# Fixing the matrix engine's issue order in the batch loop, and ordering the first softmax behind the value evacuation

A Trainium2 kernel in Tile, reviewed for correctness before it was run.

## The reference

~~~python
import numpy as np
import jax
import jax.numpy as jnp
def _softmax(x, axis=-1):
    return jax.nn.softmax(x, axis=axis)
def _gelu(x):
    return jax.nn.gelu(x, approximate=True)
def _silu(x):
    return jax.nn.silu(x)
def _sigmoid(x):
    return jax.nn.sigmoid(x)
def _layernorm(x, axis=-1, eps=1e-05):
    m = jnp.mean(x, axis=axis, keepdims=True)
    v = jnp.var(x, axis=axis, keepdims=True)
    return (x - m) / jnp.sqrt(v + eps)
def _scatter_add(tgt, idx, src, axis=0):
    return tgt.at[idx].add(src)
def _segment_sum(src, seg, n):
    return jax.ops.segment_sum(src, seg, n)
kernel_name = 'mk_xattn_seq_d1_seqx_r2_59d396'
def setup_inputs(seed: int=0):
    np.random.seed(seed)
    _w = jnp.asarray
    def _rec_inputs():
        import jax
        import jax.numpy as jnp
        _rk = jax.random.key(seed)
        x = -0.0001548 + 1 * jax.random.normal(jax.random.fold_in(_rk, 1), (16, 100, 640), jnp.float32)
        _lenS = 100 - jax.random.randint(jax.random.fold_in(_rk, 7), (16,), 0, max(1, 100 // 4) + 1, jnp.int32)
        _lenS2 = 722 - jax.random.randint(jax.random.fold_in(_rk, 8), (16,), 0, max(1, 722 // 4) + 1, jnp.int32)
        _ctx_768P = jax.random.normal(jax.random.fold_in(_rk, 11), (16, 16, 384), jnp.float32)
        _ctx_768c = jax.random.dirichlet(jax.random.fold_in(_rk, 511), 0.3 * jnp.ones((16,), jnp.float32), (16, 722))
        _ctx_768t = jnp.einsum('bsk,bkd->bsd', _ctx_768c, _ctx_768P)
        _ctx_768t = _ctx_768t * jax.lax.rsqrt(jnp.mean(jnp.square(_ctx_768t)) + 1e-12) * 0.953939
        ctx_768 = 0.00141353 + 0.998943 * (_ctx_768t + 0.3 * jax.random.normal(jax.random.fold_in(_rk, 611), (16, 722, 384), jnp.float32))
        return (x, ctx_768)
    x, ctx_768 = _rec_inputs()
    def _L0_xattn_setup():
        import jax, jax.numpy as jnp
        import numpy as np
        HEADS = 8
        NUM_TOKENS = 4
        CROSS_ATTENTION_DIM = 384
        def _mha(q, k, v, heads=HEADS):
            B, Sq, H = q.shape
            Sk = k.shape[1]
            d = H // heads
            qh = q.reshape(B, Sq, heads, d).transpose(0, 2, 1, 3)
            kh = k.reshape(B, Sk, heads, d).transpose(0, 2, 1, 3)
            vh = v.reshape(B, Sk, heads, d).transpose(0, 2, 1, 3)
            scores = jnp.einsum('bhqd,bhkd->bhqk', qh, kh) * jnp.asarray(d, q.dtype) ** (-0.5)
            probs = jax.nn.softmax(scores, axis=-1)
            out = jnp.einsum('bhqk,bhkd->bhqd', probs, vh)
            return out.transpose(0, 2, 1, 3).reshape(B, Sq, H)
        key = jax.random.key(seed)
        ks = jax.random.split(key, 10)
        B, S, H, CAD, T = (4, 512, 640, CROSS_ATTENTION_DIM, NUM_TOKENS)
        sc = 0.02
        return {'hidden_states': jax.random.normal(ks[0], (B, S, H), jnp.float32), 'encoder_hidden_states': jax.random.normal(ks[1], (B, 77 + T, CAD), jnp.float32), 'Wq': jax.random.normal(ks[2], (H, H), jnp.float32) * sc, 'Wk': jax.random.normal(ks[3], (CAD, H), jnp.float32) * sc, 'Wv': jax.random.normal(ks[4], (CAD, H), jnp.float32) * sc, 'Wq_ca': jax.random.normal(ks[5], (T, H), jnp.float32) * sc, 'Wk_ca': jax.random.normal(ks[6], (CAD, H), jnp.float32) * sc, 'Wv_ca': jax.random.normal(ks[7], (CAD, H), jnp.float32) * sc, 'Wout': jax.random.normal(ks[8], (H, H), jnp.float32) * sc, 'b_out': jnp.zeros((H,), jnp.float32)}
    _L0_xattn_all = _L0_xattn_setup()
    _L0_xattn_in = {k: v for k, v in _L0_xattn_all.items() if k in ('Wq', 'Wk', 'Wv', 'Wq_ca', 'Wk_ca', 'Wv_ca', 'Wout', 'b_out')}
    del _L0_xattn_all
    return {'x': x, 'ctx_768': ctx_768, 'L0_xattn_Wq': _L0_xattn_in['Wq'], 'L0_xattn_Wk': _L0_xattn_in['Wk'], 'L0_xattn_Wv': _L0_xattn_in['Wv'], 'L0_xattn_Wq_ca': _L0_xattn_in['Wq_ca'], 'L0_xattn_Wk_ca': _L0_xattn_in['Wk_ca'], 'L0_xattn_Wv_ca': _L0_xattn_in['Wv_ca'], 'L0_xattn_Wout': _L0_xattn_in['Wout'], 'L0_xattn_b_out': _L0_xattn_in['b_out']}
def reference(x, ctx_768, L0_xattn_Wq, L0_xattn_Wk, L0_xattn_Wv, L0_xattn_Wq_ca, L0_xattn_Wk_ca, L0_xattn_Wv_ca, L0_xattn_Wout, L0_xattn_b_out):
    import jax
    import jax.numpy as jnp
    def _L0_xattn_ref(hidden_states, encoder_hidden_states, Wq, Wk, Wv, Wq_ca, Wk_ca, Wv_ca, Wout, b_out):
        import jax, jax.numpy as jnp
        import numpy as np
        HEADS = 8
        NUM_TOKENS = 4
        CROSS_ATTENTION_DIM = 384
        def _mha(q, k, v, heads=HEADS):
            B, Sq, H = q.shape
            Sk = k.shape[1]
            d = H // heads
            qh = q.reshape(B, Sq, heads, d).transpose(0, 2, 1, 3)
            kh = k.reshape(B, Sk, heads, d).transpose(0, 2, 1, 3)
            vh = v.reshape(B, Sk, heads, d).transpose(0, 2, 1, 3)
            scores = jnp.einsum('bhqd,bhkd->bhqk', qh, kh) * jnp.asarray(d, q.dtype) ** (-0.5)
            probs = jax.nn.softmax(scores, axis=-1)
            out = jnp.einsum('bhqk,bhkd->bhqd', probs, vh)
            return out.transpose(0, 2, 1, 3).reshape(B, Sq, H)
        residual = hidden_states
        unet_size = residual.shape[1]
        end_pos = encoder_hidden_states.shape[1] - NUM_TOKENS
        enc = encoder_hidden_states[:, :end_pos, :]
        ca = encoder_hidden_states[:, end_pos:, :]
        query = hidden_states @ Wq
        keyt = enc @ Wk
        valt = enc @ Wv
        hs = _mha(query, keyt, valt)
        ca_q1 = jnp.einsum('btc,th->bch', ca, Wq_ca)
        indices = np.linspace(0, CROSS_ATTENTION_DIM - 1, unet_size).astype(np.int64)
        ca_q1 = ca_q1[:, indices, :]
        ca_hs1 = _mha(ca_q1, residual, residual)
        ca_q2 = ca_hs1 @ Wq
        ca_k2 = ca @ Wk_ca
        ca_v2 = ca @ Wv_ca
        ca_hs2 = _mha(ca_q2, ca_k2, ca_v2)
        out = hs + ca_hs2
        out = out @ Wout + b_out
        out = out + residual
        return out
    x = _L0_xattn_ref(x, ctx_768, L0_xattn_Wq, L0_xattn_Wk, L0_xattn_Wv, L0_xattn_Wq_ca, L0_xattn_Wk_ca, L0_xattn_Wv_ca, L0_xattn_Wout, L0_xattn_b_out)
    return x
_drawn_inputs = setup_inputs
def setup_inputs(seed=0):
    import zlib
    import numpy as np
    out = dict(_drawn_inputs(seed))
    spreads = {'L0_xattn_b_out': (0.0, 0.1)}
    factors = {'L0_xattn_Wq': 8.0, 'L0_xattn_Wk': 8.0, 'L0_xattn_Wq_ca': 8.0, 'L0_xattn_Wk_ca': 8.0}
    for name, (base, spread) in spreads.items():
        noise = np.random.default_rng([zlib.crc32(name.encode()), seed]).standard_normal(out[name].shape)
        drawn = base * np.exp(spread * noise) if base else spread * noise
        out[name] = jnp.asarray(drawn.astype(out[name].dtype))
    for name, factor in factors.items():
        out[name] = (out[name] * factor).astype(out[name].dtype)
    return out
~~~

## The kernel before

This version passed the check below.

~~~python
from contextlib import ExitStack, nullcontext
import concourse.bass as bass
import concourse.tile as tile
from concourse import mybir
from concourse.masks import make_identity
from concourse._compat import with_exitstack
F32 = mybir.dt.float32
AF = mybir.ActivationFunctionType
ALU = mybir.AluOpType
AX = mybir.AxisListType
PSUM = bass.MemoryType.PSUM
B, S, H = 16, 100, 640
NH, D = 8, 80
CAD, T = 384, 4
SK = 722 - T
P = 128
HC = H // P
CC = CAD // P
KH = SK // 2
KC = [(u + k, min(P, KH - k)) for u in (0, KH) for k in range(0, KH, P)]
NP = len(KC) // 2
ROWS = NH * S
NB = ROWS // 32
OC = [(r, min(P, (B - 1) * S - r)) for r in range(0, (B - 1) * S, P)] + [((B - 1) * S, S)]
HT = NH * T
QC = [(0, 64), (64, S)]
QZ = [(0, 32), (32, 64), (64, 96), (96, S)]
SCALE = float(D) ** -0.5
LOW = -3.0e38
HEADS = [range(c * P // D, ((c + 1) * P - 1) // D + 1) for c in range(HC)]
NHC = max(len(r) for r in HEADS)
PIECES = []
for h in range(NH):
    lo = h * D
    while lo < (h + 1) * D:
        c = lo // P
        hi = min((h + 1) * D, (c + 1) * P)
        PIECES.append((h, c, lo - h * D, lo - c * P, hi - lo))
        lo = hi
GROUPS = [
    (0, [-1, 0, 1]),
    (2, [1, 2, 3, -1]),
    (4, [3, -1, 4]),
    (5, [-1, 4, 5, 6]),
    (8, [6, 7, -1]),
]
NG = 4
RG = 4
def packed(w, c):
    if c < 4:
        lo = (c // 2) * D + 32 * (c % 2)
        return w.rearrange("(r k) n -> r k n", r=RG)[:, lo : lo + 32]
    return w.rearrange("(h k) n -> h k n", h=NH)[:, 64:]
S1, S2, S4 = range(3)
T1, T2, T4 = range(3)
@with_exitstack
def kernel_body(
    ctx: ExitStack,
    tc: tile.TileContext,
    x: bass.AP,
    xt: bass.AP,
    enct: bass.AP,
    cat: bass.AP,
    cas: bass.AP,
    wq: bass.AP,
    wqt: bass.AP,
    wkt: bass.AP,
    wv: bass.AP,
    wqcat: bass.AP,
    wkca: bass.AP,
    wvca: bass.AP,
    wout: bass.AP,
    bout: bass.AP,
    out: bass.AP,
):
    nc = tc.nc
    const = ctx.enter_context(tc.tile_pool(name="const", bufs=1))
    inp = ctx.enter_context(tc.tile_pool(name="inp", bufs=2))
    qpool = ctx.enter_context(tc.tile_pool(name="qpool", bufs=1))
    main = ctx.enter_context(tc.tile_pool(name="main", bufs=1))
    small = ctx.enter_context(tc.tile_pool(name="small", bufs=1))
    dram = ctx.enter_context(
        tc.tile_pool(name="dram", bufs=1, space=bass.MemoryType.DRAM)
    )
    ps4 = ctx.enter_context(tc.tile_pool(name="ps4", bufs=1, space=PSUM))
    ps1 = ctx.enter_context(tc.tile_pool(name="ps1", bufs=4, space=PSUM))
    def psum4(name):
        return ps4.tile([P, RG, 512], F32, tag="ps4", name=name)
    def psum1(name):
        return ps1.tile([P, 512], F32, tag="ps1", name=name)
    def wide(name):
        return main.tile([P, ROWS], F32, tag="wide", name=name, bufs=3)
    def scores_tile(name):
        return main.tile([P, ROWS], F32, tag="st", name=name, bufs=len(KC))
    def hs_tile(name):
        return main.tile([P, H], F32, tag="hs", name=name)
    def hsT_tile(name):
        return main.tile([P, HC, P], F32, tag="hsT", name=name, bufs=2)
    def xn_tile(name):
        return main.tile([P, H], F32, tag="xn", name=name, bufs=3)
    def vb_tile(name):
        return main.tile([P, T, H], F32, tag="vb", name=name)
    def load_x(p):
        xT = inp.tile([P, 2, HC, S], F32, tag="xT", name=f"xT_{p}")
        nc.sync.dma_start(
            out=xT, in_=xt[2 * p : 2 * p + 2].rearrange("b p c s -> p b c s")
        )
        return xT
    def enc_tile(name):
        enc = inp.tile([P, CC * SK + 3 * KH], F32, tag="enc", name=name)
        return (
            enc[:, : CC * SK].rearrange("p (c k) -> p c k", c=CC),
            enc[:, CC * SK :].rearrange("p (j k) -> p j k", j=3),
        )
    def load_enc(b):
        enc = enc_tile(f"enc_{b}")
        nc.sync.dma_start(out=enc[0], in_=enct[b])
        return enc
    def in_order(dma):
        tc.keep_in_program_order(dma)
    wv_sb = const.tile([P, CC, H], F32, name="wv_sb")
    wq_sb = const.tile([P, HC, H], F32, name="wq_sb")
    wk_sb = const.tile([P, CC, H], F32, name="wk_sb")
    kT = const.tile([P, HC, SK], F32, name="kT")
    wout_sb = const.tile([P, HC, H], F32, name="wout_sb")
    bias = const.tile([P, H], F32, name="bias")
    wv2 = const.tile([P, 3, H // 2], F32, name="wv2")
    wk2 = const.tile([P, 3, 2, P], F32, name="wk2")
    wk4 = const.tile([P, P], F32, name="wk4")
    wvca_sb = enc_tile("wvca")[0][:, :, :H]
    enc = enc_tile("enc_0")
    for c in range(CC):
        in_order(nc.sync.dma_start(out=enc[0][:, c, :P], in_=enct[0][:, c, :P]))
        for cols in [slice(0, H // 2), slice(H // 2, H)] if c == 0 else [slice(0, H)]:
            nc.scalar.dma_start(
                out=wv_sb[:, c, cols], in_=wv[c * P : (c + 1) * P, cols]
            )
    for lo, hi in [(P, KH), (KH, SK)]:
        in_order(nc.sync.dma_start(out=enc[0][:, :, lo:hi], in_=enct[0][:, :, lo:hi]))
    tokens = vb_tile("tokens")
    cat_sb = tokens[:, CC, : CC * B * T].rearrange("p (c n) -> p c n", c=CC)
    wkca_sb = tokens[:, :CC, :]
    in_order(nc.sync.dma_start(out=cat_sb, in_=cat.rearrange("p c b t -> p c (b t)")))
    in_order(nc.sync.dma_start(out=wkca_sb, in_=wkca.rearrange("(c p) n -> p c n", p=P)))
    wqt_sb = wout_sb
    in_order(nc.sync.dma_start(out=wqt_sb, in_=wqt.rearrange("(c p) r -> p c r", p=P)))
    xT = inp.tile([P, 2, HC, S], F32, tag="xT", name="xT_0")
    in_order(nc.sync.dma_start(out=xT, in_=xt[0:2].rearrange("b p c s -> p b c s")))
    for c in range(HC):
        in_order(nc.sync.dma_start(out=kT[:, c, :CAD], in_=packed(wkt, c)))
    wq_in = [scores_tile(f"wq_{c}")[:, :H] for c in range(HC)]
    for c in range(HC):
        in_order(nc.sync.dma_start(out=wq_in[c], in_=wq[c * P : (c + 1) * P]))
    in_order(nc.sync.dma_start(out=wvca_sb, in_=wvca.rearrange("(c p) n -> p c n", p=P)))
    vs = []
    for i in range(NP):
        v = const.tile([KC[i][1], 4, NH // 2, D + 1], F32, name=f"v_{i}")
        nc.gpsimd.memset(v[:, :, :, D : D + 1], 1.0)
        vs.append(v)
    def block(i, g):
        return vs[i % NP][:, 2 * (i // NP) + g]
    m2 = const.tile([P, HC, NG, HT], F32, name="m2")
    nc.gpsimd.memset(m2, 0.0)
    for h, c, r, s, k in PIECES:
        nc.gpsimd.dma_start(
            out=m2[s : s + k, c, GROUPS[c][1].index(-1), h * T : (h + 1) * T],
            in_=wqcat[h * D + r : h * D + r + k, :],
        )
    hmask = const.tile([P, HC, NHC], F32, name="hmask")
    nc.gpsimd.memset(hmask, 1.0)
    for c in range(HC):
        first = c * P - HEADS[c][0] * D
        nc.gpsimd.affine_select(
            out=hmask[:, c], in_=hmask[:, c], compare_op=ALU.is_ge, fill=0.0,
            base=first, pattern=[[-D, NHC]], channel_multiplier=1,
        )
        nc.gpsimd.affine_select(
            out=hmask[:, c], in_=hmask[:, c], compare_op=ALU.is_ge, fill=0.0,
            base=D - 1 - first, pattern=[[D, NHC]], channel_multiplier=-1,
        )
    ident = const.tile([P, P], F32, name="ident")
    make_identity(nc, ident)
    qmask = const.tile([P, 2], F32, name="qmask")
    m = const.tile([P, HC, B, HT], F32, name="m")
    e1 = const.tile([P, ROWS], F32, name="e1")
    nc.gpsimd.memset(e1[96:, :], LOW)
    ys = []
    for j in range(2):
        y = const.tile([S, NH, HT + 1], F32, name=f"y_{j}")
        nc.gpsimd.memset(y[:, :, HT:], 1.0)
        ys.append(y)
    def first_values(i, enc, engines):
        k, n = KC[i]
        for g, engine in enumerate(engines):
            v_ps = psum1(f"v_ps_0_{i}_{g}")
            for c in range(CC):
                nc.tensor.matmul(
                    v_ps[:n, : H // 2],
                    enc[0][:, c, k : k + n],
                    wv_sb[:, c, g * (H // 2) : (g + 1) * (H // 2)],
                    start=(c == 0),
                    stop=(c == CC - 1),
                )
            engine(
                block(i, g)[:, :, :D],
                v_ps[:n, : H // 2].rearrange("p (h d) -> p h d", d=D),
            )
    class Blocks:
        def __init__(self, name, a, w, to, view, swap):
            self.name, self.a, self.w, self.to, self.view = name, a, w, to, view
            self.swap = swap
        def sum(self, j, *products, first=False, last=False):
            bank = self.banks[j]
            for i, (a, w) in enumerate(products):
                a, w = self.a[a], self.w[w]
                left, right = (w, a) if self.swap else (a, w)
                nc.tensor.matmul(
                    bank[: left.shape[1], : right.shape[1]],
                    left,
                    right,
                    start=(first and i == 0),
                    stop=(last and i == len(products) - 1),
                    skip_group_check=True,
                )
            return self.view(bank)
        def first_half(self, room=None):
            self.banks = (
                [room[:, j] for j in range(4)]
                if room is not None
                else [psum1(f"{self.name}_ps_{j}") for j in range(4)]
            )
            c11, c12, c21, c22 = self.to
            m = self.sum(0, ("11", "11"), first=True)
            self.copies = [nc.scalar.copy(c22, m)]
            m = self.sum(3, ("S2", "T2"), first=True)
            nc.vector.tensor_tensor(c21, m, c22, ALU.add)
            m = self.sum(1, ("S1", "T1"), first=True)
            nc.vector.tensor_tensor(c22, m, c22, ALU.add)
            m = self.sum(2, ("S3", "T3"), first=True)
            nc.vector.tensor_tensor(c22, m, c22, ALU.add)
        def second_half(self):
            c11, c12, c21, c22 = self.to
            m = self.sum(0, ("12", "21"), ("31", "31"), last=True)
            self.copies.append(nc.scalar.copy(c11, m))
            m = self.sum(1, ("S4", "22"), ("31", "32"), last=True)
            nc.vector.tensor_tensor(c12, m, c21, ALU.add)
            m = self.sum(2, ("22", "T4"), ("32", "31"), last=True)
            nc.vector.tensor_tensor(c21, m, c21, ALU.add)
            m = self.sum(3, ("32", "32"), last=True)
            nc.vector.tensor_tensor(c22, m, c22, ALU.add)
    def sums(to, raw):
        (a11, a12), (a21, a22) = raw
        for out, left, right, op in (
            (to[S1], a21, a22, ALU.add),
            (to[S2], to[S1], a11, ALU.subtract),
            (a21, a11, a21, ALU.subtract),
            (to[S4], a12, to[S2], ALU.subtract),
        ):
            nc.gpsimd.tensor_tensor(out, left, right, op)
    def weight_sums(to, raw):
        (w11, w12), (w21, w22) = raw
        for out, left, right, op in (
            (to[T1], w12, w11, ALU.subtract),
            (to[T2], w22, to[T1], ALU.subtract),
            (w12, w22, w12, ALU.subtract),
            (to[T4], w21, to[T2], ALU.subtract),
        ):
            nc.gpsimd.tensor_tensor(out, left, right, op)
    def enc_sums(enc):
        raw, to = enc
        sums(
            [to[:, j] for j in range(3)],
            [[raw[:, c, u * KH : (u + 1) * KH] for c in range(2)] for u in range(2)],
        )
    def a_blocks(enc, k, n):
        raw, to = enc
        half = lambda c, u: raw[:, c, u * KH + k : u * KH + k + n]
        blocks = {j: to[:, i, k : k + n] for j, i in (("S1", S1), ("S2", S2), ("S4", S4))}
        blocks |= {"11": half(0, 0), "12": half(1, 0), "S3": half(0, 1), "22": half(1, 1)}
        return blocks | {"31": half(2, 0), "32": half(2, 1)}
    def w_blocks(raw, to):
        blocks = {"T1": to(T1), "T2": to(T2), "T3": raw(0, 1), "T4": to(T4)}
        return blocks | {
            f"{c + 1}{u + 1}": raw(c, u) for c in range(CC) for u in range(2)
        }
    wv_blocks = w_blocks(
        lambda c, u: wv_sb[:, c, u * (H // 2) : (u + 1) * (H // 2)],
        lambda j: wv2[:, j],
    )
    wk_blocks = [
        w_blocks(
            lambda c, u: wk_sb[:, c, (2 * i + u) * P : (2 * i + u + 1) * P],
            lambda j: wk2[:, j, i],
        )
        for i in range(2)
    ]
    def values(b, i, enc):
        k, n = KC[i]
        return Blocks(
            f"v_{b}_{i}",
            a_blocks(enc, k, n),
            wv_blocks,
            [vs[i][:, j, :, :D] for j in range(4)],
            lambda m: m[:n, : H // 2].rearrange("p (h d) -> p h d", d=D),
            False,
        )
    def queries_tiles(p):
        return [
            qpool.tile([P, n, 2, 2 * S], F32, tag=tag, name=f"{tag}_{p}")
            for tag, n in (("qp", 2), ("qz", 1))
        ]
    def queries(p, xT, tiles, n):
        qp, qz = tiles
        q_ps = psum1(f"q_ps_{p}_{n}")
        for c in range(HC):
            nc.tensor.matmul(
                q_ps[:, : 2 * S].rearrange("p (j s) -> p j s", j=2),
                wq_sb[:, c, n * P : (n + 1) * P],
                xT[:, :, c, :],
                start=(c == 0),
                stop=(c == HC - 1),
            )
        if n < 4:
            nc.scalar.copy(qp[:, n // 2, n % 2], q_ps[:, : 2 * S])
        else:
            for u in range(2):
                nc.scalar.mul(
                    qz[:, 0, :, u * S : (u + 1) * S],
                    q_ps[:, : 2 * S].rearrange("p (j s) -> p j s", j=2),
                    qmask[:, u : u + 1],
                )
    def keys1(b, n, products):
        copies = []
        for g in range(2):
            k_ps = psum1(f"kT_ps_{b}_{n}_{g}")
            for c, (w, a) in enumerate(products[g]):
                nc.tensor.matmul(
                    k_ps[:, :KH], w, a, start=(c == 0), stop=(c == CC - 1)
                )
            copies.append(nc.scalar.copy(kT[:, n, g * KH : (g + 1) * KH], k_ps[:, :KH]))
        return copies
    def first_keys(enc):
        for n in range(HC):
            keys1(
                0,
                n,
                [
                    [
                        (wk_sb[:, c, n * P : (n + 1) * P], enc[0][:, c, k : k + KH])
                        for c in range(CC)
                    ]
                    for k in (0, KH)
                ],
            )
    def last_keys(b, enc):
        a = a_blocks(enc, 0, KH)
        w1, w2, w3 = (wk_sb[:, c, 4 * P :] for c in range(CC))
        return keys1(
            b,
            4,
            [
                [(w1, a["11"]), (w2, a["12"]), (w3, a["31"])],
                [(w1, a["S1"]), (wk4, a["22"]), (w3, a["32"])],
            ],
        )
    def key_blocks(b, i, enc):
        return Blocks(
            f"k_{b}_{i}",
            a_blocks(enc, 0, KH),
            wk_blocks[i],
            [kT[:, 2 * i + u, k : k + KH] for k in (0, KH) for u in range(2)],
            lambda m: m[:, :KH],
            True,
        )
    def scores(b, g, tiles):
        qp, qz = tiles
        s_ps = psum4(f"s_ps_{b}_{g}")
        for a in range(2):
            k, n = KC[2 * g + a]
            for c in range(HC):
                for r in range(RG):
                    rows = slice(32 * r, 32 * r + 32)
                    if c < 4:
                        rhs = qp[rows, c // 2, c % 2, (b % 2) * S : (b % 2 + 1) * S]
                        lo, hi = (c // 2) * S, (c // 2 + 1) * S
                    else:
                        rhs, lo, hi = qz[rows, 0, b % 2], 0, 2 * S
                    nc.tensor.matmul(
                        s_ps[:n, r, 256 * a + lo : 256 * a + hi],
                        kT[rows, c, k : k + n],
                        rhs,
                        start=(a == 0 and c == 0),
                        stop=(c == HC - 1),
                        skip_group_check=True,
                    )
        es = []
        for a in range(2):
            i = 2 * g + a
            n = KC[i][1]
            e = scores_tile(f"st_{b}_{i}")[:n]
            copied = nc.scalar.copy(
                e.rearrange("p (r q) -> p r q", r=RG),
                s_ps[:n, :, 256 * a : 256 * a + 2 * S],
            )
            es.append(e)
        return es, copied
    def wait_for(ins, other):
        tc.add_manual_dep(
            ins.ins,
            other.ins.name,
            mybir.DependencyInfo(
                mybir.DependencyClass.Sync, mybir.DependencyReason.DATA
            ),
            reason="apart",
        )
    def over_partitions(top, name):
        turned = wide(f"turned_{name}").rearrange("p (b k) -> p b k", k=32)
        nc.vector.transpose(turned.rearrange("p b k -> p (b k)"), top)
        quad = small.tile([P, NB], F32, tag="quad", name=f"quad_{name}")
        nc.vector.tensor_reduce(quad, turned, AX.X, ALU.max)
        side = small.tile([32, 4, NB], F32, tag="side", name=f"side_{name}")
        for j in range(4):
            nc.vector.tensor_copy(side[:, j, :], quad[32 * j : 32 * j + 32, :])
        mx = small.tile([P, NB], F32, tag="mx", name=f"mx_{name}")
        nc.vector.tensor_reduce(mx[:32], side.rearrange("p q b -> p b q"), AX.X, ALU.max)
        for j in range(1, 4):
            nc.vector.tensor_copy(mx[32 * j : 32 * j + 32, :], mx[:32])
        spread = wide(f"spread_{name}").rearrange("p (b k) -> p b k", k=32)
        nc.vector.tensor_copy(spread, mx.unsqueeze(2).to_broadcast([P, NB, 32]))
        over = wide(f"over_{name}")
        nc.vector.transpose(over, spread.rearrange("p b k -> p (b k)"))
        return over
    def keys(b):
        for c, (_, groups) in enumerate(GROUPS):
            at = [i for i, h in enumerate(groups) if h >= 0]
            n, step = len(at), at[1] - at[0]
            nc.gpsimd.tensor_tensor(
                m2[:, c, at[0] : at[-1] + 1 : step, :],
                m[:, c, b, :].unsqueeze(1).to_broadcast([P, n, HT]),
                hmask[:, c, :n].unsqueeze(2).to_broadcast([P, n, HT]),
                ALU.mult,
            )
    class Second:
        def __init__(self, b, xT):
            self.b, self.xT = b, xT[:, b % 2]
            self.ca = small.tile([S, T, S], F32, tag="ca", name=f"ca_{b}", bufs=2)
            nc.sync.dma_start(
                out=self.ca, in_=cas[b].unsqueeze(0).to_broadcast([S, T, S])
            )
        def products(self):
            b = self.b
            y_ps = psum1(f"y_ps_{b}")
            for c, (to, groups) in enumerate(GROUPS):
                n = len(groups)
                nc.tensor.matmul(
                    y_ps[:S, to * HT : (to + n) * HT],
                    self.xT[:, c, :],
                    m2[:, c, :n, :].rearrange("p h k -> p (h k)"),
                    start=(c == 0),
                    stop=(c == HC - 1),
                    skip_group_check=True,
                )
            self.g = g = small.tile([S, NH, T], F32, tag="g", name=f"g_{b}")
            nc.vector.tensor_reduce(
                g.rearrange("p h t -> p (h t)"),
                y_ps[:S, : 15 * HT].rearrange("p (j u k) -> p u k j", u=5, k=HT)[:, 0],
                AX.X,
                ALU.add,
            )
            self.y = ys[b % 2]
            self.copied = nc.scalar.copy(
                self.y[:, :, :HT].rearrange("p (u h) k -> p u h k", u=2),
                y_ps[:S, HT : 11 * HT].rearrange("p (u h k) -> p u h k", u=2, h=5)[
                    :, :, :4, :
                ],
            )
        def scores1(self, behind=None):
            b, g = self.b, self.g
            e = e1[:S].rearrange("p (h s) -> p h s", h=NH)
            for t in range(T):
                to = e if t == 0 else product_tile(f"e1_{b}_{t}")[:S].rearrange(
                    "p (h s) -> p h s", h=NH
                )
                first = nc.gpsimd.tensor_tensor(
                    to,
                    self.ca[:, t, :].unsqueeze(1).to_broadcast([S, NH, S]),
                    g[:, :, t].unsqueeze(2).to_broadcast([S, NH, S]),
                    ALU.mult,
                )
                if t:
                    nc.gpsimd.tensor_tensor(e, e, to, ALU.add)
                elif behind:
                    wait_for(first, behind)
        def softmax1(self):
            over = over_partitions(e1, f"1_{self.b}")
            nc.vector.tensor_tensor(e1[:S], e1[:S], over[:S], ALU.subtract)
        def exponentials1(self):
            with tc.issue_after(copied.ins):
                nc.scalar.activation(e1[:S], e1[:S], AF.Exp, scale=SCALE)
        def softmax2(self):
            b = self.b
            z_ps = psum1(f"z_ps_{b}")
            for h in range(NH):
                for lo, hi in QZ:
                    nc.tensor.matmul(
                        z_ps[lo:hi, h * (HT + 1) : (h + 1) * (HT + 1)],
                        e1[:S, h * S + lo : h * S + hi],
                        self.y[:, h, :],
                        start=True,
                        stop=True,
                    )
            z_v = z_ps[:S, : NH * (HT + 1)].rearrange("p (h k) -> p h k", h=NH)
            rz = small.tile([S, NH], F32, tag="rz", name=f"rz_{b}")
            nc.vector.reciprocal(rz.unsqueeze(2), z_v[:, :, HT:])
            z = small.tile([S, NH, HT], F32, tag="z", name=f"z_{b}")
            nc.vector.tensor_tensor(
                z, z_v[:, :, :HT], rz.unsqueeze(2).to_broadcast([S, NH, HT]), ALU.mult
            )
            s2 = small.tile([S, NH, T], F32, tag="s2", name=f"s2_{b}")
            nc.vector.tensor_reduce(
                s2.rearrange("p h t -> p (h t)"),
                z.rearrange("p h k -> p k h"),
                AX.X,
                ALU.add,
            )
            mx = small.tile([S, NH], F32, tag="mx2", name=f"mx2_{b}")
            nc.vector.tensor_reduce(mx, s2, AX.X, ALU.max)
            e = small.tile([S, NH, T], F32, tag="e2", name=f"e2_{b}")
            nc.vector.tensor_tensor(
                e, s2, mx.unsqueeze(2).to_broadcast([S, NH, T]), ALU.subtract
            )
            nc.scalar.activation(e, e, AF.Exp, scale=SCALE)
            sm = small.tile([S, NH], F32, tag="sm2", name=f"sm2_{b}")
            nc.vector.tensor_reduce(sm, e, AX.X, ALU.add)
            nc.vector.reciprocal(sm, sm)
            p2 = small.tile([S, NH, T], F32, tag="p2", name=f"p2_{b}")
            nc.vector.tensor_tensor(
                p2, e, sm.unsqueeze(2).to_broadcast([S, NH, T]), ALU.mult
            )
            self.p2 = p2
            self.vb = vb = vb_tile(f"vb_{b}")
            nc.gpsimd.dma_start(
                out=vb[:S],
                in_=va_d[b * T : (b + 1) * T, :].unsqueeze(0).to_broadcast([S, T, H]),
            )
        def values2(self, behind=None):
            b, p2, vb = self.b, self.p2, self.vb
            self.hs2 = main.tile([S, H], F32, tag="hs2", name=f"hs2_{b}")
            sums = self.hs2.rearrange("p (h d) -> p h d", h=NH)
            for t in range(T):
                to = sums if t == 0 else product_tile(f"hs2_{b}_{t}")[:S, :H].rearrange(
                    "p (h d) -> p h d", h=NH
                )
                first = nc.gpsimd.tensor_tensor(
                    to,
                    vb[:S, t, :].rearrange("p (h d) -> p h d", h=NH),
                    p2[:, :, t].unsqueeze(2).to_broadcast([S, NH, D]),
                    ALU.mult,
                )
                if t:
                    nc.gpsimd.tensor_tensor(sums, sums, to, ALU.add)
                elif behind:
                    wait_for(first, behind)
    def product_tile(name):
        return main.tile([P, ROWS], F32, tag="product", name=name)
    hsTs = {}
    class Last:
        def __init__(self, b):
            self.b = b
            self.split = b == B - 1
            self.t_ps = None
        def load(self):
            self.xn = {}
            for r, (lo, n) in enumerate(OC):
                if not self.b * S < lo + n <= (self.b + 1) * S:
                    continue
                xn = self.xn[r] = xn_tile(f"xn_{r}")
                nc.sync.dma_start(
                    out=xn[:n], in_=x.rearrange("b s n -> (b s) n")[lo : lo + n]
                )
                nc.gpsimd.tensor_tensor(xn[:n], xn[:n], bias[:n], ALU.add)
        def transpose(self, chunks=[(0, HC)]):
            b, hs = self.b, self.hs
            if not self.t_ps:
                self.t_ps = psum1(f"hst_ps_{b}")
            t_v = self.t_ps[:, : HC * S].rearrange("p (c s) -> p c s", c=HC)
            for c0, c1 in chunks:
                for c in range(c0, c1):
                    nc.tensor.transpose(
                        t_v[:, c], hs[:S, c * P : (c + 1) * P], ident[:S, :S]
                    )
                for r, (lo, n) in enumerate(OC):
                    first, end = max(lo, b * S), min(lo + n, (b + 1) * S)
                    if first >= end:
                        continue
                    if r not in hsTs:
                        hsTs[r] = hsT_tile(f"hsT_{r}")
                    nc.scalar.copy(
                        hsTs[r][:, c0:c1, first - lo : end - lo],
                        t_v[:, c0:c1, first - b * S : end - b * S],
                    )
        def project(self):
            for r, xn in self.xn.items():
                lo, n = OC[r]
                o_ps = [psum1(f"o_ps_{r}_{k}") for k in range(2)]
                order = [(c, k) for k in range(2) for c in range(HC)]
                if self.split:
                    order.sort(key=lambda ck: (ck[0] >= 2, ck[1]))
                for c, k in order:
                    nc.tensor.matmul(
                        o_ps[k][:n, : H // 2],
                        hsTs[r][:, c, :n],
                        wout_sb[:, c, k * (H // 2) : (k + 1) * (H // 2)],
                        start=(c == 0),
                        stop=(c == HC - 1),
                    )
                o_v = out.rearrange("b s n -> (b s) n")[lo : lo + n]
                for k in range(2):
                    cols = slice(k * (H // 2), (k + 1) * (H // 2))
                    nc.vector.tensor_tensor(
                        xn[:n, cols], o_ps[k][:n, : H // 2], xn[:n, cols], ALU.add
                    )
                    if self.split:
                        nc.sync.dma_start(out=o_v[:, cols], in_=xn[:n, cols])
                if not self.split:
                    nc.sync.dma_start(out=o_v, in_=xn[:n])
    act, dve = nc.scalar.copy, nc.vector.tensor_copy
    idle = small.tile([P, P], F32, tag="idle", name="idle")
    nc.vector.memset(idle, 0.0)
    idle_ps = psum1("idle_ps")
    for _ in range(5):
        nc.tensor.matmul(idle_ps[:, :P], idle, idle, start=True, stop=True)
    for i in range(4):
        first_values(i, enc, (act, dve))
    k2_ps = psum1("k2_ps")
    for n in range(HC):
        for c in range(CC):
            for lo in (0, 64):
                nc.tensor.matmul(
                    k2_ps[lo : lo + 64, n * B * T : (n + 1) * B * T],
                    wkca_sb[:, c, n * P + lo : n * P + lo + 64],
                    cat_sb[:, c, :],
                    start=(c == 0),
                    stop=(c == CC - 1),
                )
    k2T, at = [], 0
    room = scores_tile("k2T")
    for n, heads in enumerate(HEADS):
        cols = len(heads) * B * T
        k2T.append(room[:, at : at + cols])
        at += cols
        nc.vector.tensor_tensor(
            k2T[n].rearrange("p (h k) -> p h k", h=len(heads)),
            k2_ps[:, n * B * T : (n + 1) * B * T]
            .unsqueeze(1)
            .to_broadcast([P, len(heads), B * T]),
            hmask[:, n, : len(heads)].unsqueeze(2).to_broadcast([P, len(heads), B * T]),
            ALU.mult,
        )
    for c in range(HC):
        m_ps = psum1(f"m_ps_{c}")
        for n, heads in enumerate(HEADS):
            nc.tensor.matmul(
                m_ps[:, heads[0] * B * T : (heads[-1] + 1) * B * T],
                wqt_sb[:, n, c * P : (c + 1) * P],
                k2T[n],
                start=(n == 0),
                stop=(n == HC - 1),
                skip_group_check=True,
            )
        copied = nc.vector.tensor_copy(
            m[:, c].rearrange("p b (h t) -> p h b t", h=NH),
            m_ps.rearrange("p (h b t) -> p h b t", h=NH, b=B),
        )
    second = Second(0, xT)
    keys(0)
    for c in range(HC):
        w_ps = psum1(f"w_ps_{c}")
        for cc in range(CC):
            nc.tensor.transpose(
                w_ps[:, cc * P : (cc + 1) * P], kT[:, c, cc * P : (cc + 1) * P], ident
            )
        (dve if c % 2 else act)(
            wk_sb[:, :, c * P : (c + 1) * P],
            w_ps[:, : CC * P].rearrange("p (a n) -> p a n", a=CC),
        )
    second.products()
    second.scores1()
    keys(1)
    for c in range(HC):
        for u in range(2):
            nc.vector.tensor_copy(
                wq_sb[:, c, 2 * u * P : 2 * (u + 1) * P].rearrange(
                    "p (a r k) -> p a r k", a=2, r=RG
                ),
                wq_in[c].rearrange("p (r k) -> p r k", r=RG)[:, :, u * D : u * D + 64]
                .rearrange("p r (a k) -> p a r k", a=2),
            )
        nc.vector.tensor_copy(
            wq_sb[:, c, 4 * P :].rearrange("p (h k) -> p h k", h=NH),
            wq_in[c].rearrange("p (h k) -> p h k", h=NH)[:, :, 64:],
        )
    first_keys(enc)
    va = wide("va")[:, : H // 2]
    va_ps = psum1("va_ps")
    for c in range(CC):
        for n in range(2):
            nc.tensor.matmul(
                va_ps[n * B * T : (n + 1) * B * T, : H // 2],
                cat_sb[:, c, :],
                wvca_sb[:, c, n * (H // 2) : (n + 1) * (H // 2)],
                start=(c == 0),
                stop=(c == CC - 1),
            )
    nc.scalar.copy(va, va_ps[:, : H // 2])
    va_d = dram.tile([B * T, H], F32, name="va_d")
    for n in range(2):
        nc.scalar.dma_start(
            out=va_d[:, n * (H // 2) : (n + 1) * (H // 2)],
            in_=va[n * B * T : (n + 1) * B * T],
        )
    with tc.issue_after(copied.ins):
        nc.vector.tensor_reduce(
            qmask, ident.rearrange("p (r u k) -> p u r k", r=RG, u=2), AX.XY, ALU.add
        )
    tiles = queries_tiles(0)
    for n in range(HC):
        queries(0, xT, tiles, n)
    nc.gpsimd.dma_start(out=bias, in_=bout[0].partition_broadcast(P))
    last = None
    ctx.enter_context(tc.manual_schedule(engines={mybir.EngineType.Pool}))
    for b in range(B):
        p = b // 2
        e_in, now = enc, second
        if b % 2 == 0 and b + 2 < B:
            xT_next = load_x(p + 1)
        if b + 1 < B:
            enc = load_enc(b + 1)
            second = Second(b + 1, xT_next if b % 2 else xT)
        if b == 0:
            nc.sync.dma_start(out=wout_sb, in_=wout.rearrange("(c p) n -> p c n", p=P))
        mine = Last(b)
        if b in (0, B - 1):
            with tc.issue_after(added.ins) if last else nullcontext():
                now.softmax1()
        st, copied = scores(b, 0, tiles)
        if b:
            v = values(b, 0, e_in)
            v.first_half()
        else:
            weight_sums(
                [wk2[:, j] for j in range(3)],
                [
                    [
                        wk_sb[:, c, : 4 * P].rearrange("p (i u n) -> p u i n", i=2, u=2)[:, u]
                        for u in range(2)
                    ]
                    for c in range(2)
                ],
            )
            nc.gpsimd.tensor_tensor(
                wk4, wk_sb[:, 1, 4 * P :], wk_sb[:, 0, 4 * P :], ALU.subtract
            )
            first_values(4, e_in, (act, dve))
            now.exponentials1()
        if b + 1 < B:
            enc_sums(enc)
        if last:
            last.load()
        if b == B - 1:
            mine.load()
        top = wide(f"top_{b}")
        nc.vector.tensor_tensor(top, st[0], st[1], ALU.max)
        more, copied = scores(b, 1, tiles)
        st += more
        if b:
            if b == B - 1:
                now.exponentials1()
            v.second_half()
        else:
            first_values(5, e_in, (act, dve))
            now.softmax2()
            now.values2()
        for i in (2, 3):
            n = KC[i][1]
            nc.vector.tensor_tensor(top[:n], top[:n], st[i], ALU.max)
        if 0 < b < B - 1:
            now.softmax1()
        more, copied = scores(b, 2, tiles)
        st += more
        if 0 < b < B - 1:
            now.exponentials1()
        if last:
            last.transpose()
        for i in (4, 5):
            n = KC[i][1]
            nc.vector.tensor_tensor(top[:n], top[:n], st[i], ALU.max)
        if b:
            vb, vc = (values(b, i, e_in) for i in (1, 2))
            room = psum4(f"room_{b}")
            vb.first_half()
            vc.first_half(room)
        over = over_partitions(top, f"{b}")
        if b == B - 1:
            now.softmax2()
            now.values2()
        if b:
            vb.second_half()
            vc.second_half()
        if last:
            last.project()
        if b + 1 < B:
            second.products()
        if 0 < b < B - 1:
            now.softmax2()
        if b == 0:
            second.scores1()
            weight_sums(
                [wv2[:, j] for j in range(3)],
                [
                    [wv_sb[:, c, u * (H // 2) : (u + 1) * (H // 2)] for u in range(2)]
                    for c in range(2)
                ],
            )
        copies = []
        if b + 1 < B:
            ka, kb = (key_blocks(b + 1, i, enc) for i in range(2))
            room = psum4(f"room1_{b}")
            ka.first_half(room)
            kb.first_half()
        for i, (k, n) in enumerate(KC):
            less = nc.vector.tensor_tensor(st[i], st[i], over[:n], ALU.subtract)
        if b + 1 < B:
            ka.second_half()
            kb.second_half()
            copies = ka.copies[1:] + kb.copies[1:] + last_keys(b + 1, enc)
        for i, e in enumerate(st):
            after = copies[(0, 1, 1, 1, 1, 2)[i]] if copies else None
            with tc.issue_after(after.ins) if after else nullcontext():
                nc.scalar.activation(e, e, AF.Exp, scale=SCALE)
        if 0 < b < B - 1:
            now.values2(less)
            second.scores1()
        if b + 2 < B:
            keys(b + 2)
        if b % 2 and b + 1 < B:
            xT, tiles = xT_next, queries_tiles(p + 1)
            for n in range(HC):
                queries(p + 1, xT, tiles, n)
        mine.hs = hs = hs_tile(f"hs_{b}")
        hs2 = now.hs2
        for g in range(2):
            a_ps = psum1(f"a_ps_{b}_{g}")
            a_v = a_ps[:S, : 4 * (D + 1)].rearrange("p (h e) -> p h e", e=D + 1)
            for h in range(4 * g, 4 * g + 4):
                if b == B - 1 and h == NH - 1:
                    mine.transpose([(0, 2)])
                for i in range(len(KC)):
                    for lo, hi in QC:
                        nc.tensor.matmul(
                            a_v[lo:hi, h % 4],
                            st[i][:, h * S + lo : h * S + hi],
                            block(i, h // 4)[:, h % 4],
                            start=(i == 0),
                            stop=(i == len(KC) - 1),
                        )
            rs = small.tile([S, 4], F32, tag="rs", name=f"rs_{b}_{g}")
            nc.vector.reciprocal(rs.unsqueeze(2), a_v[:, :, D : D + 1])
            cols = slice(4 * g * D, 4 * (g + 1) * D)
            nc.vector.tensor_tensor(
                hs[:S, cols].rearrange("p (h d) -> p h d", h=4),
                a_v[:, :, :D],
                rs.unsqueeze(2).to_broadcast([S, 4, D]),
                ALU.mult,
            )
            added = nc.vector.tensor_tensor(
                hs[:S, cols], hs[:S, cols], hs2[:, cols], ALU.add
            )
        last = mine
    last.transpose([(2, HC)])
    last.project()
def kernel(
    x,
    ctx_768,
    L0_xattn_Wq,
    L0_xattn_Wk,
    L0_xattn_Wv,
    L0_xattn_Wq_ca,
    L0_xattn_Wk_ca,
    L0_xattn_Wv_ca,
    L0_xattn_Wout,
    L0_xattn_b_out,
):
    import numpy as np
    import concourse.bacc as bacc
    from concourse.bass_utils import run_bass_kernel_spmd
    x, ctx = np.asarray(x), np.asarray(ctx_768)
    enc, ca = ctx[:, :SK], ctx[:, SK:]
    picked = np.linspace(0, CAD - 1, S).astype(np.int64)
    arrays = {
        "x": x,
        "xt": x.reshape(B, S, HC, P).transpose(0, 3, 2, 1),
        "enct": enc.reshape(B, SK, CC, P).transpose(0, 3, 2, 1),
        "cat": ca.reshape(B, T, CC, P).transpose(3, 2, 0, 1),
        "cas": ca[:, :, picked],
        "wq": np.asarray(L0_xattn_Wq),
        "wqt": np.asarray(L0_xattn_Wq).T,
        "wkt": np.asarray(L0_xattn_Wk).T,
        "wv": np.asarray(L0_xattn_Wv),
        "wqcat": np.asarray(L0_xattn_Wq_ca).T,
        "wkca": np.asarray(L0_xattn_Wk_ca),
        "wvca": np.asarray(L0_xattn_Wv_ca),
        "wout": np.asarray(L0_xattn_Wout),
        "bout": np.asarray(L0_xattn_b_out).reshape(1, H),
    }
    arrays = {f"in_{n}": np.ascontiguousarray(a) for n, a in arrays.items()}
    nc = bacc.Bacc("TRN2", target_bir_lowering=False, num_devices=1)
    args = [
        nc.dram_tensor(n, a.shape, mybir.dt.from_np(a.dtype), kind="ExternalInput").ap()
        for n, a in arrays.items()
    ]
    args.append(nc.dram_tensor("out_0", (B, S, H), F32, kind="ExternalOutput").ap())
    with tile.TileContext(nc) as tc:
        kernel_body(tc, *args)
    r = run_bass_kernel_spmd(nc, [arrays], core_ids=[0])
    return r.results[0]["out_0"]
~~~

## The change

The change puts TensorE under the same manual schedule as the Pool engine, so that inside the batch loop its matmuls issue in the order in which the code writes them. In the middle trips it also queues the Vector work of `softmax1` behind the last evacuation of the first value block, through a new handle `self.done` and `tc.issue_after`. The aim is that the PSUM banks held by the value block are freed before the long reduction takes VectorE, and that the scores and value products interleave as laid out by hand.

~~~diff
--- before.py
+++ after.py
@@ -246,9 +246,9 @@
             nc.vector.tensor_tensor(c12, m, c21, ALU.add)
             m = self.sum(2, ("22", "T4"), ("32", "31"), last=True)
             nc.vector.tensor_tensor(c21, m, c21, ALU.add)
             m = self.sum(3, ("32", "32"), last=True)
-            nc.vector.tensor_tensor(c22, m, c22, ALU.add)
+            self.done = nc.vector.tensor_tensor(c22, m, c22, ALU.add)
     def sums(to, raw):
         (a11, a12), (a21, a22) = raw
         for out, left, right, op in (
             (to[S1], a21, a22, ALU.add),
@@ -727,9 +727,11 @@
     for n in range(HC):
         queries(0, xT, tiles, n)
     nc.gpsimd.dma_start(out=bias, in_=bout[0].partition_broadcast(P))
     last = None
-    ctx.enter_context(tc.manual_schedule(engines={mybir.EngineType.Pool}))
+    ctx.enter_context(
+        tc.manual_schedule(engines={mybir.EngineType.Pool, mybir.EngineType.PE})
+    )
     for b in range(B):
         p = b // 2
         e_in, now = enc, second
         if b % 2 == 0 and b + 2 < B:
@@ -784,9 +786,10 @@
         for i in (2, 3):
             n = KC[i][1]
             nc.vector.tensor_tensor(top[:n], top[:n], st[i], ALU.max)
         if 0 < b < B - 1:
-            now.softmax1()
+            with tc.issue_after(v.done.ins):
+                now.softmax1()
         more, copied = scores(b, 2, tiles)
         st += more
         if 0 < b < B - 1:
             now.exponentials1()
~~~

## The check

The check is the build for the chip, then a run in the instruction-level simulator with its race detector on. The run must end, and the outputs must be finite and agree with the reference within bounds. The ways it can end:

A. it passes
B. a data race: two accesses to the same memory (SBUF, PSUM or DRAM) that nothing orders, a PSUM bank conflict among them
C. a semaphore race: a wait that different increments can meet, or an increment or clear that is not ordered with a wait and can change what the wait sees
D. deadlock or hang: instructions wait on each other for ever, whether the build finds the cycle, the simulator stops, or the run times out
E. NaN or inf turns up in an output or on the way
F. wrong values: finite, but they differ from the reference by more than the check allows
G. a read of memory that was never written or still holds another tile's data, or an access out of bounds
H. the build refuses the kernel: no space, an operand or instruction that the hardware rules do not allow, or a check of the builder such as low-precision accumulation
I. the chip stops the program with an error

## The review, before the run

Arithmetic, shapes and access patterns are untouched. The risk is order: program order on PE must now be feasible with the slots available. `ps1` has `bufs=4` and `ps4` has `bufs=1`. Each first write must find a slot whose old tile needs no later PE instruction.

**New edge.** `v.done` is the last DVE add of `v.second_half()`, traced before `softmax1` on every trip with 0 < b < 15. The NoSync edge points backwards in the code and closes no cycle. `v` is the `Blocks` object there, because `if b:` has set it, so `.done` exists.

**`ps4`.** The order is `s_ps_b_0`, `s_ps_b_1`, `s_ps_b_2`, `room_b`, `room1_b`. Score tiles end with their ACT copies, before the next allocation. `room_b` ends with `vc.second_half()`, before `ka.first_half(room)`. Safe.

**`ps1`, trip 0.** `first_values` takes two tiles per call and evacuates them. `z_ps_0` and `y_ps_1` are single tiles. `kb.first_half()` takes all four, and only DVE subtractions and `ka.second_half()` come before `kb.second_half()`. `last_keys` and `a_ps` follow. Safe.

**`ps1`, trips 1 to 14.** `v.first_half()` takes four, and until `v.second_half()` PE does only `scores(b, 1)`, which uses `ps4`. `last.transpose()` takes one and ACT empties it. `vb.first_half()` takes four. `over_partitions` uses no PSUM, and `vb.second_half()` is the next user of those banks. `last.project()`, `second.products()` and `now.softmax2()` all come later. Safe.

**`ps1`, trip 15.** This place deserves the least trust. The code runs:

- `vb.first_half()` with no `room`, so `[psum1(...) for j in range(4)]` takes 4 of 4 slots. All four banks are accumulated into and read again in `second_half`, so none can be released.
- `vc.first_half(room)` in `ps4`.
- `if b == B - 1: now.softmax2()`, which begins with `z_ps = psum1(...)` and 32 matmuls into it. This is a fifth `ps1` tile.
- Only afterwards `vb.second_half()`, whose PE products and evacuations release the four banks.

While PE was free to reorder, the z matmuls could wait for a slot and the second-half matmuls could pass them, since those allocate no new `ps1` tile. With `mybir.EngineType.PE` in the manual schedule, the z matmuls stand ahead of `vb.second_half()` on the same engine. They need a slot that only `vb.second_half()` frees, and `vb.second_half()` cannot issue before them. No other engine can break this cycle. Trips 1 to 14 escape because their `softmax2` is called after the second halves.

**Trip 15, end.** `a_ps_15_0`, `a_ps_15_1` and `hst_ps_15` make at most three live tiles. The transpose placed before the last head needs only columns 0 to 255, from the first group of heads. Safe if reached.

**SBUF tags.** `wide` holds `top_b` plus two of turned/spread/over at a time, because turned dies at its reduction. `st` has six slots for six tiles. At most two `hsT` chunks are live, as 100 rows never touch three 128-row chunks. `hs` is read by `last.transpose()` before its next write. `enc` and `xT` have two live tiles at most.

**Accumulation bits.** Each Strassen-like bank is opened by a `first=True` product and owned alone until `last=True`. PE order preserves this.

**Races, semaphores, numerics.** Tile generates the waits, and a NoSync edge removes none. The computed values are the same.

The cycle is over slots, so the scheduler should find it at build, before any simulation. The remaining doubt is whether the manual schedule is strict enough to stop a blocked instruction being passed.

Chances: A 6%, B 1%, C 1%, D 88%, E 0.5%, F 1%, G 1%, H 1%, I 0.5%.

Forecast: D

## The result

The version deadlocked.

~~~text
DeadlockException: Deadlock detected!
Tile z_ps_15_8904 (needed by I-8905, InstMatmult from kernel.py::505) is waiting for a slot of tag 'ps1' of pool 'ps1' (bufs=4); all of that tag's slots are held by v_15_1_ps_0_8866, v_15_1_ps_1_8867, v_15_1_ps_2_8868, v_15_1_ps_3_8869.
If the tiles on a line above must be live at the same time, raise bufs= for their tag or give some of them another tag.
  line 926, in kernel: with tile.TileContext(nc) as tc:
~~~

## The repair

A later version passed the same check. Against the failing version:

~~~diff
--- before.py
+++ after.py
@@ -798,15 +798,15 @@
         for i in (4, 5):
             n = KC[i][1]
             nc.vector.tensor_tensor(top[:n], top[:n], st[i], ALU.max)
+        if b == B - 1:
+            now.softmax2()
+            now.values2()
         if b:
             vb, vc = (values(b, i, e_in) for i in (1, 2))
             room = psum4(f"room_{b}")
             vb.first_half()
             vc.first_half(room)
         over = over_partitions(top, f"{b}")
-        if b == B - 1:
-            now.softmax2()
-            now.values2()
         if b:
             vb.second_half()
             vc.second_half()
~~~

## Which parts matter

Each of these was run through the same check:

- only the part of the repair at lines 801 to 801 (from `if b:`) of the failing version: deadlocked, as before

## Why

The fault is a slot cycle on the tag `ps1` in the last trip, b = 15. It arises because TensorE now has to follow code order.

`psum1` draws from a pool with `bufs=4`. On trip 15 the code does the following, in this order:

1. `vb.first_half()` is called without `room`, so it takes `[psum1(f"{self.name}_ps_{j}") for j in range(4)]`. Here `vb` is `values(b, 1, e_in)`, so the tiles are `v_15_1_ps_0` to `v_15_1_ps_3`. These are the four holders in the message.
2. `vc.first_half(room)` uses the `ps4` tile and takes no `ps1` slot.
3. Under `if b == B - 1:`, `now.softmax2()` opens `z_ps = psum1(f"z_ps_{b}")` and writes 32 matmuls into it. This is the waiter, `z_ps_15`.
4. `vb.second_half()` comes next. It adds the remaining products to the same four banks and evacuates each of them.

So the holders stand before the waiter in code order, and the instructions that would release the holders stand after it. `z_ps_15` needs a fifth slot. A slot comes free only after matmuls of `vb.second_half()`. The line `tc.manual_schedule(engines={mybir.EngineType.Pool, mybir.EngineType.PE})` keeps those matmuls behind the z matmuls on the same engine. Neither side can go first, and the build reports this.

The version before the change had the same code order here and passed, with only Pool in the manual schedule. PE was then free to issue the second-half matmuls first. Trips 1 to 14 are not caught, because there `softmax2` is called after both second halves.

The repair moves `now.softmax2()` and `now.values2()` above `vb.first_half()`. The z matmuls then take a slot while the banks of `v` and of `last.transpose()` are used up or being emptied. The reciprocal and multiply on VectorE free that slot with no help from a later PE instruction. `vb.first_half()` can then take its four slots. This is a cure, because the demand for a fifth live tile is gone and nothing is hidden from the check.

The repair has two halves: inserting the calls above, and deleting them below. The run of the insertion alone deadlocked as before. It leaves the old call between `vb.first_half()` and `vb.second_half()`, so the deletion is what breaks the cycle. Deletion alone was not run. By the code it would leave `hs2 = now.hs2` on trip 15 with nothing to read, so the insertion is needed for the result.

The other edits of the change, `self.done` and `tc.issue_after(v.done.ins)`, stay in the repaired version, which passes. They are not part of the cycle. `now.values2()` touches no PSUM; it moves along with `softmax2`, whose results it reads, and has no part in the cycle.

The tool's hint to raise `bufs=` has no room here. `ps4` is four banks and `ps1` is another four, which is all eight banks of a partition.

Not settled: whether calling `softmax2` after both second halves, as the middle trips do, would also pass (not run), and what either order costs in time.

## On a chip

The build stops, so no program reaches a chip. If this order were issued anyway, it would hang: the Trainium skill's page "TensorE: Matmul & The Clock Gate" says that MATMULs start and complete in program order, so z matmuls waiting for a bank would block the later matmuls that lead to its release. That is an inference from the skill page and the code; no chip run is shown.

## The review in hindsight

The review was right in letter and in place. The deciding step was to count `ps1` on trip 15 apart from trips 1 to 14: "`vb.first_half()` with no `room`, so `[psum1(...) for j in range(4)]` takes 4 of 4 slots", then "This is a fifth `ps1` tile", placed before `vb.second_half()`. The tool names exactly that waiter and those four holders.

It also explained why the same text had been harmless while PE could reorder, and why the middle trips escape. That separates the new engine in the schedule from the new `issue_after` edge, and the repaired version, which keeps the edge, agrees.

Its one stated doubt was whether the manual schedule is strict enough to stop a blocked instruction being passed. The deadlock settles it for this build.

A small gap: the `ps1` walk does not list the tiles of `queries` in odd trips. Each is emptied by ScalarE with no help from a later PE instruction, so nothing followed from it.

## What to carry to other kernels

When an engine is moved from free scheduling to program order, recount every pool that engine writes or reads, in code order, and ask of each new tile whether the release of its slot depends on an instruction written later on that same engine. A split operation that holds all slots between its two halves leaves no slot for another tile of that tag that the same in-order engine would write in between. Count the special trips (`b == 0`, `b == B - 1`) separately, because their calls stand in other places. Moving a call takes both the insertion and the deletion: here the insertion alone still deadlocked.
